# A change to a kernel

A Trainium2 kernel in raw Bass for eight cores. Each change is traced through the code before it is run; then its result is given, and at the end why.

## The inputs

From the reference program:

~~~python
kernel_name = 'mk_adj_resnorm_d1_adj_r2_a68433'
_drawn_inputs = setup_inputs
def setup_inputs(seed: int=0):
    np.random.seed(seed)
    _w = jnp.asarray
    def _rec_inputs():
        import jax
        import jax.numpy as jnp
        _gk = jax.random.key(seed)
        x = 7.22e-05 + 1 * jax.random.normal(jax.random.fold_in(_gk, 1), (3327, 512), jnp.float32)
        _w = (1.0 + jnp.arange(3327, dtype=jnp.float32)) ** (-0.5)
        _w = _w / _w.mean()
        _pij = jnp.clip(0.00480914 * _w[:, None] * _w[None, :], 0.0, 1.0)
        _a = jax.random.uniform(jax.random.fold_in(_gk, 2), (3327, 3327)) < _pij
        adj = _a.astype(jnp.int32)
        return (x, adj)
    x, adj = _rec_inputs()
    def _L0_gnn_setup():
        import jax, jax.numpy as jnp
        import numpy as np
        N, D, O = (4096, 512, 512)
        key = jax.random.key(seed)
        ks = jax.random.split(key, 6)
        s = 1.0 / np.sqrt(D)
        x = jax.random.normal(ks[0], (N, D), dtype=jnp.float32)
        adj = jax.random.randint(ks[1], (N, N), 0, 2, dtype=jnp.int32)
        Wf = jax.random.normal(ks[2], (D, D), dtype=jnp.float32) * s
        Wg = jax.random.normal(ks[3], (D, D), dtype=jnp.float32) * s
        W = jax.random.normal(ks[4], (D, O), dtype=jnp.float32) * s
        bf = jnp.zeros((D,), dtype=jnp.float32)
        bg = jnp.zeros((D,), dtype=jnp.float32)
        bW = jnp.zeros((O,), dtype=jnp.float32)
        return {'x': x, 'adj': adj, 'Wf': Wf, 'bf': bf, 'Wg': Wg, 'bg': bg, 'W': W, 'bW': bW}
    _L0_gnn_all = _L0_gnn_setup()
    _L0_gnn_in = {k: v for k, v in _L0_gnn_all.items() if k in ('Wf', 'bf', 'Wg', 'bg', 'W', 'bW')}
    del _L0_gnn_all
    return {'x': x, 'adj': adj, 'L0_gnn_Wf': _L0_gnn_in['Wf'], 'L0_gnn_bf': _L0_gnn_in['bf'], 'L0_gnn_Wg': _L0_gnn_in['Wg'], 'L0_gnn_bg': _L0_gnn_in['bg'], 'L0_gnn_W': _L0_gnn_in['W'], 'L0_gnn_bW': _L0_gnn_in['bW']}
def setup_inputs(seed=0):
    import zlib
    import numpy as np
    out = dict(_drawn_inputs(seed))
    spreads = {'L0_gnn_bf': (0.0, 0.1), 'L0_gnn_bg': (0.0, 0.46), 'L0_gnn_bW': (0.0, 0.1)}
    factors = {}
    for name, (base, spread) in spreads.items():
        noise = np.random.default_rng([zlib.crc32(name.encode()), seed]).standard_normal(out[name].shape)
        drawn = base * np.exp(spread * noise) if base else spread * noise
        out[name] = jnp.asarray(drawn.astype(out[name].dtype))
    for name, factor in factors.items():
        out[name] = (out[name] * factor).astype(out[name].dtype)
    return out
~~~

## The kernel

This version passes the check below. Parts that the changes do not touch are left out, as marked.

~~~python
from contextlib import ExitStack
import concourse.bass as bass
from concourse import mybir
ALU = mybir.AluOpType
ACT = mybir.ActivationFunctionType
AX = mybir.AxisListType
F32 = mybir.dt.float32
F16 = mybir.dt.float16
BF16 = mybir.dt.bfloat16
I32 = mybir.dt.int32
RED_MAX = bass.bass_isa.ReduceOp.max
NCORES = 8
P = 128
EPS = 1e-5
TOP = 14
PSCALE = float(2 ** TOP)
MASKED = float(2.0 ** 126)
PAD_BIAS = -1e30
LEAST_MAX = float(2.0 ** -30)
EXPONENT_BITS = 0x7F800000
HALF_BIAS = float(127 << 22)
SCALE_BITS = float((TOP + 2 * 127) << 23)
def gnn_kernel(nc, xq, xT, x_nat, adjT, x_rows, Wf, bf_cols, WgT, bg_cols, W, bW, out):
    KC, NQ = xq.shape[1:]
    T, D = x_nat.shape[1:]
    HQ = NQ // 2
    QT = HQ // 2
    ROWS = [min(P, NQ - i * P) for i in range(-(-NQ // P))]
    NR = len(ROWS)
    NPAIR = T // 2
    assert NQ == 4 * QT and NR == 4 and ROWS[-1] < P and T % 2 == 0 and KC * P == D
    SUM_GROWTH = 2.0 ** -12
    assert T * P < 2 ** 12
# ... lines 34 to 39 stand in the diff
    END_GROUPS = (4, 2, 2)
    END_TILES = sum(END_GROUPS)
    START_TILES = 12
    TAIL_TILES = 4
    Y_CUT = D // 2
    WARM_UP = 6
    HALVES = ((0, HQ), (HQ, NQ))
    FULL = (T - END_TILES) // 2
    units = [(2 * p, 2, 0, NQ) for p in range(FULL)]
# ... lines 49 to 55 left out
    soft += [(a, 2, 0, NQ) for a in range(START_TILES, T, 2)]
# ... lines 57 to 61 left out
    with ExitStack() as ctx:
        def sb(name, shape, dt):
            return ctx.enter_context(nc.sbuf_tensor(name, shape, dt))
        def sem(name):
            return ctx.enter_context(nc.semaphore(name))
# ... lines 67 to 74 stand in the diff
        att = S[:, :, :].rearrange("p t n -> p (t n)").bitcast(F16).rearrange("p (t h s n) -> p t h s n", t=T, h=2, s=2)
        adj_t = sb("adj_t", [P, ADJ_RING, 2, NQ], I32)
        sign = sb("sign", [P, SIGN_RING, 2 * NQ], BF16)
        v32 = sb("v32", [P, V_RING, 2, D], F32)
        qs = sb("qs", [P, 2, KC, NQ], F16)
        nb = sb("nb", [P, NQ], F32)
        top = sb("top", [P, 2, NQ], F32)
        total = sb("total", [P, 2, NQ], F32)
        row = sb("row", [P, NQ], F32)
        fold = sb("fold", [P, 2, HQ], F32)
        m_all = sb("m_all", [P, NQ], F32)
        ident = sb("ident", [P, P], F32)
        ones = sb("ones", [P, P], F32)
# ... lines 88 to 90 left out
        Wf_s = in_S(0, KC, D)
        WgT_s = in_S(KC * D, KC, D)
        xq_s = in_S(2 * KC * D, KC, NQ)
        f32 = in_S(2 * KC * D + KC * NQ, KC, NQ)
        fbg = in_S(2 * KC * D + 2 * KC * NQ, 1, NQ)[:, 0, :]
        xs_flat = xs[:, 0:2 * FULL, :, :].rearrange("p t s d -> p (t s d)").bitcast(F32)
        E_SIZE = 2 * NQ
        E = xs_flat[:, 0:E_RING * E_SIZE].rearrange("p (r n) -> p r n", r=E_RING)
        W_AT = E_RING * E_SIZE
        W_n = xs_flat[:, W_AT:W_AT + KC * D].rearrange("p (c d) -> p c d", c=KC)
        Ws = xs_flat[:, W_AT + KC * D:W_AT + 2 * KC * D].bitcast(F16).rearrange("p (s c d) -> p s c d", s=2, c=KC)
        Y_AT = W_AT + 2 * KC * D
        y = xs_flat[:, Y_AT:Y_AT + NR * D].rearrange("p (h d) -> p h d", h=NR)
        bWs = xs_flat[:, Y_AT + NR * D:Y_AT + (NR + 1) * D]
        u_s = qs
        Y_PARTS = [(i, 0, D, bank) for i, bank in enumerate((0, 1, 4))] + [(3, 0, Y_CUT, 5), (3, Y_CUT, D, 2)]
        bf_c = sb("bf_c", [P, KC], F32)
        bg_c = sb("bg_c", [P, KC], F32)
# ... lines 109 to 120 stand in the diff
        table_loaded = sb("table_loaded", [P, 1], F32)
        top_col = sb("top_col", [P, NQ // QT], F32)
        fin = sb("fin", [P, 6, NR], F32)
        RECIPROCAL, FACTOR, VARIANCE, RSTD, MINUS_MEAN, SHIFT = range(6)
        bn6 = sb("bn6", [P, len(Y_PARTS), 6], F32)
        bn2 = sb("bn2", [P, NR, 2], F32)
        ps = ctx.enter_context(nc.psum_tensor("ps", [P, 8, 512], F32))
        F_BANK, Q_BANK, NB_BANK = 0, 4, 0
        U_BANKS, SUM_BANK = (2, 3, 6, 7), 5
        TURN_BANK, MAX_BANK = (6, 4), (7, 5)
        f_in = [sem(f"f_in{k}") for k in range(KC)]
        wf0_in = [sem(f"wf0_in{h}") for h in range(2)]
        wg_in = [sem(f"wg_in{k}") for k in range(KC)]
        biases_in, w_in, bW_in, y_in = sem("biases_in"), sem("w_in"), sem("bW_in"), sem("y_in")
        x_in = [sem(f"x_in{n}") for n in range(NX)]
        adj_in = [sem(f"adj_in{n}") for n in range(ADJ_RING)]
        v_in = [sem(f"v_in{n}") for n in range(V_RING)]
# ... lines 138 to 147 stand in the diff
        v_scaled, v_hi, v_lo_early, v_lo = sem("v_scaled"), sem("v_hi"), sem("v_lo_early"), sem("v_lo")
        scores_done, evacuated, sign_ready, masked = (sem("scores_done"), sem("evacuated"), sem("sign_ready"),
                                                      sem("masked"))
        topped, folded, row_top, turned = sem("topped"), sem("folded"), sem("row_top"), sem("turned")
        col_ready, spread, m_ready = sem("col_ready"), sem("spread"), sem("m_ready")
        lowered, lowered_early, exp_done = sem("lowered"), sem("lowered_early"), sem("exp_done")
        att_hi, att_lo = sem("att_hi"), sem("att_lo")
        summed, row_total, sum_done, factor_ready = sem("summed"), sem("row_total"), sem("sum_done"), sem("factor_ready")
        W_hi, W_lo, u_done, u_hi, u_lo = sem("W_hi"), sem("W_lo"), sem("u_done"), sem("u_hi"), sem("u_lo")
        y_biased, y_done, y_ready = sem("y_biased"), sem("y_done"), sem("y_ready")
# ... lines 158 to 167 stand in the diff
            return len([end for end in GROUP_PAIRS if end <= pair])
        def stats_of(g):
            a, b = XGROUPS[g]
            return (X_STAT + a if g else X0_STAT), X_STAT + b
        def slot_of(u):
            a, n, lo, hi = units[u]
            bank = 2 * ((u + 1) % SLOTS)
            flat = ps[:, bank:bank + 2, :].rearrange("p b n -> p (b n)")
            return flat.rearrange("p (t n) -> p t n", t=1024 // (512 if hi - lo == NQ else 256))[:, 0:n, 0:hi - lo]
# ... lines 177 to 182 left out
        def spread_over(vec, unit):
            a, n, lo, hi = unit
            return vec[:, lo:hi].unsqueeze(1).to_broadcast([P, n, hi - lo])
# ... lines 186 to 191 left out
        def adj_slot(pair):
            return (pair - NPAIR) % ADJ_RING
# ... lines 194 to 206 left out
        def _(sp):
# ... lines 208 to 211 left out
            for k in range(KC):
                sp.dma_start(WgT_s[:, k, :], WgT[:, k, :]).then_inc(wg_in[k], 16)
# ... lines 214 to 219 left out
            for n, (a, b) in enumerate(XPIECES):
# ... lines 221 to 223 left out
                sp.dma_start(x_all[:, a:b, :], xT[:, a:b, :]).then_inc(x_in[n], 16)
# ... lines 225 to 231 left out
            for pair in range(ADJ_RING, NPAIR):
# ... lines 233 to 237 left out
            sp.dma_start(W_n, W).then_inc(w_in, 16)
            for i, n in enumerate(ROWS):
                sp.dma_start(y[0:n, i, :], x_rows[i * P:i * P + n, :]).then_inc(y_in, 16)
            sp.dma_start(bWs, bW.rearrange("(a d) -> a d", a=1).to_broadcast([P, D])).then_inc(bW_in, 16)
            for pair in range(V_RING + V_EARLY, NPAIR):
# ... lines 243 to 247 left out
        @block.gpsimd
        def _(pool):
            nc.gpsimd.memset(ident[:, :], 0.0).then_inc(ident_zeroed, 1)
            pool.wait_ge(ident_zeroed, 1)
            nc.gpsimd.affine_select(out=ident[:, :], in_=ident[:, :], compare_op=ALU.not_equal, fill=1.0, base=0,
# ... lines 253 to 287 stand in the diff
                nc.gpsimd.tensor_tensor(V[:, tiles, 1, :], v32[:, pair % V_RING, :, :], V[:, tiles, 0, :],
                                        ALU.subtract).then_inc(v_lo_early, 1)
            pool.wait_ge(m_ready, 1)
            for n in POOL_LOWERS:
                lower(nc.gpsimd, n).then_inc(lowered_early, 1)
            for n, unit in enumerate(soft):
                a, _, lo, hi = unit
                e = ring(E, n % E_RING, unit)
                pool.wait_ge(exp_done, n + 1)
                if a == 0:
                    nc.gpsimd.tensor_copy(total[:, :, lo:hi], e).then_inc(summed, 1)
                else:
                    pool.wait_ge(summed, n)
# ... lines 301 to 307 stand in the diff
                                    ALU.add).then_inc(y_biased, 1)
            short = slice(0, ROWS[-1])
            nc.gpsimd.tensor_tensor(y[short, NR - 1, :], y[short, NR - 1, :], bWs[short, :], ALU.add).then_inc(y_biased, 1)
            for i, n in enumerate(ROWS):
                pool.wait_ge(variance_ready, i + 1)
                nc.gpsimd.tensor_tensor(fin[0:n, RSTD, i:i + 1], fin[0:n, VARIANCE, i:i + 1], neg_half[0:n, :],
                                        ALU.pow).then_inc(rstd_ready, 1)
                if i < NR - 1:
                    pool.wait_ge(rstd_ready, i + 1)
                    nc.gpsimd.tensor_tensor(fin[:, SHIFT, i:i + 1], fin[:, MINUS_MEAN, i:i + 1],
                                            fin[:, RSTD, i:i + 1], ALU.mult).then_inc(shift_ready, 1)
        @block.scalar
        def _(act):
            for h in range(2):
                columns = slice(h * D // 2, (h + 1) * D // 2)
                act.dma_start(Wf_s[:, 0, columns], Wf[:, 0, columns]).then_inc(wf0_in[h], 16)
            act.dma_start(bf_c[:, :], bf_cols).then_inc(biases_in, 16)
# ... lines 325 to 328 left out
            def x_scale(pair):
                act.wait_ge(x_scaled, group_of(pair) + 1)
                tiles = slice(2 * pair, 2 * pair + 2)
                nc.scalar.activation(x_all[:, tiles, :], x_all[:, tiles, :], ACT.Copy,
                                     scale=col(sX[group_of(pair)])).then_inc(xs_scaled, 1)
            def x_high(pair):
                act.wait_ge(xs_scaled, pair + 1)
                tiles = slice(2 * pair, 2 * pair + 2)
                nc.scalar.copy(xs[:, tiles, 0, :], x_all[:, tiles, :]).then_inc(xs_hi, 1)
            def x_split(pair):
                x_scale(pair)
                x_high(pair)
            def x_bound(n):
                a, b = XPIECES[n]
                act.wait_ge(x_in[n], 16)
                first = (a - XPIECES[ACT_PIECES][0]) * D
                nc.scalar.activation(spare[:, first:first + (b - a) * D], x_all[:, a:b, :].rearrange("p t d -> p (t d)"),
                                     ACT.Square, accum_out=stats[:, X_STAT + n:X_STAT + n + 1]).then_inc(x_bounds, 1)
            def v_split(pair):
# ... lines 348 to 351 left out
                if pair < V_EARLY:
                    nc.scalar.activation(x, x, ACT.Copy, scale=col(sV)).then_inc(v_scaled, 1)
                    act.wait_ge(v_scaled, pair + 1)
                    nc.scalar.copy(hi, x).then_inc(v_hi, 1)
                else:
                    nc.scalar.activation(hi, x, ACT.Copy, scale=col(sV)).then_inc(v_hi, 1)
# ... lines 358 to 368 left out
            def copy_max(h):
                act.wait_ge(spread, h + 1)
                lo, hi = HALVES[h]
                nc.scalar.copy(m_all[:, lo:hi], ps[:, MAX_BANK[h], 0:HQ]).then_inc(m_ready, 1)
            def f_bias(m):
# ... lines 374 to 398 stand in the diff
            for n in range(ACT_PIECES, NX):
                x_bound(n)
            act.wait_ge(x_bounds, NX - ACT_PIECES)
            next_v, next_x = 0, GROUP_PAIRS[1]
            for u in range(2, NU):
                for _ in range(2 if u in X_TWICE else 1):
                    if next_x < NPAIR:
                        x_split(next_x)
# ... lines 407 to 413 left out
            def soften(n):
# ... lines 415 to 421 left out
                if a + tiles < T:
                    last = nc.scalar.activation(e, s, ACT.Exp)
                else:
                    nc.scalar.activation(e[:, 0:tiles - 1, :], s[:, 0:tiles - 1, :], ACT.Exp)
                    last = nc.scalar.activation(e[:, tiles - 1, :], s[:, tiles - 1, :], ACT.Exp, bias=pad_bias[:, :])
                last.then_inc(exp_done, 1)
                act.wait_ge(exp_done, n + 1)
                nc.scalar.activation(weights(unit, 0), halved(e, unit), ACT.Copy, scale=PSCALE).then_inc(att_hi, 1)
# ... lines 430 to 434 left out
            for n in range(SPLIT_SOFT, NS):
                soften(n)
                if n >= V_SOFT and next_v < NPAIR:
# ... lines 438 to 440 left out
            nc.scalar.activation(Ws[:, 0, :, :], W_n, ACT.Copy, scale=col(sW)).then_inc(W_hi, 1)
            for c in range(KC):
                act.wait_ge(u_done, c + 1)
                nc.scalar.activation(u_s[:, 0, c, :], ps[:, U_BANKS[c], 0:NQ], ACT.Copy,
                                     scale=SUM_GROWTH / PSCALE).then_inc(u_hi, 1)
            for i in range(NR - 1):
                act.wait_ge(shift_ready, i + 1)
                nc.scalar.activation(y[:, i, :], y[:, i, :], ACT.Identity, bias=fin[:, SHIFT, i:i + 1],
                                     scale=fin[:, RSTD, i:i + 1]).then_inc(out_ready, 1)
        @block.vector
        def _(dve):
            links = [0]
            def link(ins):
                links[0] += 1
                ins.then_inc(prep, 1)
                dve.wait_ge(prep, links[0])
            def amax(k, src):
                return nc.vector.tensor_reduce(stats[:, k:k + 1], src, AX.X if len(src.shape) == 2 else AX.XY, ALU.max,
# ... lines 459 to 472 stand in the diff
                return amax(X_STAT + n, x_all[:, a:b, :])
            def v_low(pair):
                dve.wait_ge(v_hi, pair + 1)
                tiles = slice(2 * pair, 2 * pair + 2)
                nc.vector.scalar_tensor_tensor(V[:, tiles, 1, :], v32[:, pair % V_RING, :, :], col(sV),
# ... lines 478 to 501 stand in the diff
            for k in range(KC):
                dve.wait_ge(f_in[k], 32 if k else 16)
                amax(XQ_STAT + k, xq_s[:, k, :])
                if k == 0:
                    for h in range(2):
# ... lines 507 to 554 stand in the diff
            for k in range(1, KC):
# ... lines 556 to 564 stand in the diff
                nc.vector.scalar_tensor_tensor(tiles_of(S, unit), slot_of(u), col(kX[group_of(unit[0] // 2)]),
                                               spread_over(nb, unit), ALU.mult, ALU.max).then_inc(evacuated, 1)
            def mask(u):
                unit = units[u]
                dve.wait_ge(evacuated, u + 1)
                dve.wait_ge(sign_ready, u + 1)
                nc.vector.scalar_tensor_tensor(tiles_of(S, unit), ring(sign, u % SIGN_RING, unit), MASKED, tiles_of(S, unit),
                                               ALU.mult, ALU.min).then_inc(masked, 1)
            tops = [0]
            def raise_top(u):
                a, n, lo, hi = units[u]
                dve.wait_ge(masked, u + 1)
                for b in range(a, a + n, 2):
                    if u == 0:
                        nc.vector.tensor_copy(top[:, :, lo:hi], S[:, b:b + 2, lo:hi]).then_inc(topped, 1)
                    else:
                        dve.wait_ge(topped, tops[0])
                        nc.vector.tensor_tensor(top[:, :, lo:hi], top[:, :, lo:hi], S[:, b:b + 2, lo:hi],
                                                ALU.max).then_inc(topped, 1)
                    tops[0] += 1
# ... lines 585 to 592 left out
            def max_column(h):
                dve.wait_ge(turned, h + 1)
                nc.vector.tensor_reduce(top_col[0:QT, 2 * h:2 * h + 2],
                                        ps[0:QT, TURN_BANK[h], 0:2 * P].rearrange("p (h n) -> p h n", h=2), AX.X,
# ... lines 597 to 599 left out
            def some_v():
                if next_v[0] < NPAIR:
# ... lines 602 to 605 left out
                lower(nc.vector, n).then_inc(lowered, 1)
            def weights_low(n):
                unit = soft[n]
                dve.wait_ge(att_hi, n + 1)
                nc.vector.scalar_tensor_tensor(weights(unit, 1), halved(ring(E, n % E_RING, unit), unit), PSCALE,
# ... lines 611 to 632 stand in the diff
            lower_unit(0)
            lower_unit(1)
            lower_unit(2)
            weights_low(0)
            mask(NU - 3)
# ... lines 638 to 640 left out
            mask(NU - 2)
            raise_top(NU - 3)
            evacuate(NU - 1)
            weights_low(3)
            mask(NU - 1)
            raise_top(NU - 2)
# ... lines 647 to 652 left out
            for n in range(SPLIT_SOFT, NS):
                if n + 1 < NS:
                    lower_unit(n + 1)
                weights_low(n)
                if n >= V_SOFT:
# ... lines 658 to 665 stand in the diff
            link(nc.vector.reciprocal(col(out_unit), col(out_unit)))
            dve.wait_ge(W_hi, 1)
            nc.vector.scalar_tensor_tensor(Ws[:, 1, :, :], W_n, col(sW), Ws[:, 0, :, :], ALU.mult,
                                           ALU.subtract).then_inc(W_lo, 1)
            for c in range(KC):
                dve.wait_ge(u_hi, c + 1)
                nc.vector.scalar_tensor_tensor(u_s[:, 1, c, :], ps[:, U_BANKS[c], 0:NQ], SUM_GROWTH / PSCALE,
                                               u_s[:, 0, c, :], ALU.mult, ALU.subtract).then_inc(u_lo, 1)
            dve.wait_ge(sum_done, 1)
            for n, tiles in ((P, slice(0, NR - 1)), (ROWS[-1], slice(NR - 1, NR))):
                link(nc.vector.reciprocal(fin[0:n, RECIPROCAL, tiles], ps[0:n, SUM_BANK, tiles]))
                nc.vector.tensor_scalar(fin[0:n, FACTOR, tiles], fin[0:n, RECIPROCAL, tiles], sc[0:n, out_unit:out_unit + 1],
                                        None, ALU.mult).then_inc(factor_ready, 1)
            dve.wait_ge(y_biased, 2)
            dve.wait_ge(factor_ready, 2)
            def residual(part):
# ... lines 682 to 684 left out
                nc.vector.scalar_tensor_tensor(y[0:n, i, lo:hi], ps[0:n, bank, 0:hi - lo], fin[0:n, FACTOR, i:i + 1],
                                               y[0:n, i, lo:hi], ALU.mult, ALU.add).then_inc(y_ready, 1)
# ... lines 687 to 694 left out
            def variance(i):
                dve.wait_ge(mean_ready, i + 1)
                n = ROWS[i]
                if i < NR - 1:
                    nc.vector.tensor_scalar(fin[0:n, MINUS_MEAN, i:i + 1], bn2[0:n, i, 0:1], -1.0, None, ALU.mult)
                nc.vector.tensor_scalar(fin[0:n, VARIANCE, i:i + 1], bn2[0:n, i, 1:2], EPS, None,
                                        ALU.add).then_inc(variance_ready, 1)
# ... lines 702 to 717 left out
            nc.vector.tensor_scalar(y[0:n, LAST, :], y[0:n, LAST, :], bn2[0:n, LAST, 0:1], fin[0:n, RSTD, LAST:LAST + 1],
                                    ALU.subtract, ALU.mult).then_inc(last_out_ready, 1)
        @block.tensor
        def _(pe):
            pe.wait_ge(ones_ready, 1)
            for _ in range(WARM_UP):
                nc.tensor.matmul(ps[:, Q_BANK, 0:P], ones[:, :], ones[:, :], start=True, stop=True)
            for k, m in [(0, m) for m in range(KC)] + [(k, m) for m in range(KC) for k in range(1, KC)]:
                pe.wait_ge(f_in[k], 32 if k else 16)
                if k == 0:
                    pe.wait_ge(wf0_in[2 * m // KC], 16)
                last = nc.tensor.matmul(ps[:, F_BANK + m, 0:NQ], Wf_s[:, k, m * P:(m + 1) * P], xq_s[:, k, :],
# ... lines 730 to 746 stand in the diff
                dst = slot_of(u)
                if first == 0:
                    pe.wait_ge(xs_lo, (a + n) // 2)
                    if u >= SLOTS:
                        pe.wait_ge(evacuated, u - SLOTS + 1)
                for j in range(first, last_tile):
                    for k in range(KC):
                        x_hi, x_lo = (xs[:, a + j, s, k * P:(k + 1) * P] for s in range(2))
                        q_high, q_rest = (qs[:, s, k, lo:hi] for s in range(2))
                        if u == 0 and j == 0:
                            pe.wait_ge(q_hi, k + 1)
                        nc.tensor.matmul(dst[:, j, :], x_hi, q_high, start=(k == 0), stop=False)
                        nc.tensor.matmul(dst[:, j, :], x_lo, q_high, start=False, stop=False)
                        if u == 0 and j == 0:
                            pe.wait_ge(q_lo, k + 1)
                        last = nc.tensor.matmul(dst[:, j, :], x_hi, q_rest, start=False, stop=(k == KC - 1))
                if last_tile == n:
                    last.then_inc(scores_done, 1)
            def turn_max(h):
                pe.wait_ge(row_top, h + 1)
                for g in range(2):
                    start = HALVES[h][0] + g * QT
                    last = nc.tensor.transpose(ps[0:QT, TURN_BANK[h], g * P:(g + 1) * P], row[:, start:start + QT], ident[:, :])
                last.then_inc(turned, 1)
            def spread_max(h):
                pe.wait_ge(col_ready, h + 1)
                for g in range(2):
                    k = 2 * h + g
                    last = nc.tensor.transpose(ps[:, MAX_BANK[h], g * QT:(g + 1) * QT],
                                               top_col[0:QT, k:k + 1].to_broadcast([QT, P]), ident[0:QT, 0:QT])
                last.then_inc(spread, 1)
            def attend(t, lo, hi, n, chunks=range(KC)):
# ... lines 779 to 781 left out
                w_hi, w_lo = (att[:, t, h, s, :] for s in range(2))
                for c in chunks:
                    dst = ps[:, U_BANKS[c], lo:hi].rearrange("p (h n) -> p h n", n=HQ)
                    x_hi, x_lo = (V[:, t, s, c * P:(c + 1) * P] for s in range(2))
                    nc.tensor.matmul(dst, x_hi, w_hi, start=(t == 0 and lo == 0), stop=False)
                    nc.tensor.matmul(dst, x_hi, w_lo, start=False, stop=False)
                    last = nc.tensor.matmul(dst, x_lo, w_hi, start=False, stop=(t == T - 1))
                return last
# ... lines 790 to 804 stand in the diff
                elif u != LAST_UNIT[0] + 2:
                    scores(u)
            for t in range(START_TILES):
                attend(t, *HALVES[0], t // 2)
                if t == START_TILES - 6:
                    turn_max(1)
                if t == START_TILES - 5:
                    spread_max(1)
            for t in range(START_TILES):
                attend(t, *HALVES[1], SPLIT_SOFT + t // 2)
# ... lines 815 to 821 stand in the diff
            pe.wait_ge(row_total, 1)
            for i, n in enumerate(ROWS):
                last = nc.tensor.matmul(ps[0:n, SUM_BANK, i:i + 1], row[:, i * P:i * P + n], ones[:, 0:1],
                                        start=True, stop=True)
            last.then_inc(sum_done, 1)
            pe.wait_ge(W_lo, 1)
            for i, lo, hi, bank in Y_PARTS:
# ... lines 829 to 831 left out
                dst = ps[0:ROWS[i], bank, 0:hi - lo]
                for k in range(KC):
                    pe.wait_ge(u_lo, k + 1)
                    u_hi_k, u_lo_k = (u_s[:, s, k, rows] for s in range(2))
                    nc.tensor.matmul(dst, u_hi_k, Ws[:, 0, k, lo:hi], start=(k == 0), stop=False)
                    nc.tensor.matmul(dst, u_hi_k, Ws[:, 1, k, lo:hi], start=False, stop=False)
                    last = nc.tensor.matmul(dst, u_lo_k, Ws[:, 0, k, lo:hi], start=False, stop=(k == KC - 1))
                last.then_inc(y_done, 1)
def build_program(nc, shapes, out_shape):
    args = [nc.dram_tensor(name, shape, I32 if name == "adjT" else F32, kind="ExternalInput").ap()
# ... lines 842 to 880 left out
~~~

## The check

Each version is built for the chip and then run in the instruction-level simulator with its race detector on. The run must end, and the outputs must be finite and agree with the reference within bounds. A version can fail by a data race, a semaphore race, a deadlock, NaN or inf, wrong values, a read of memory that it has not written, or a refusal by the build. The simulator fills memory that was never written with NaN and refuses most reads of bytes that still belong to an earlier tile.

## Change 1, to the kernel above

~~~diff
--- before.py
+++ after.py
@@ -34,6 +34,10 @@
     XPIECES = [(0, 4), (4, 8), (8, 12), (12, 16), (16, 20), (20, 24), (24, T)]
     XGROUPS = [(0, 1), (1, 2), (2, 4), (4, len(XPIECES))]
     NG = len(XGROUPS)
+    JOIN_WIDTH = (4,) + (1,) * (NG + 1)
+    JOIN_BANKS = ((0, 1), (2, 3), (0, 1), (0, 1), (6, 7), (0, 1))
+    NJ = len(JOIN_WIDTH)
+    W_JOIN = NJ - 1
     GROUP_PAIRS = [XPIECES[b - 1][1] // 2 for _, b in XGROUPS]
     ACT_PIECES = 5
     ADJ_RING, SIGN_RING, V_RING, E_RING, SLOTS = 4, 3, 3, 3, 3
@@ -67,8 +71,6 @@
         xs = sb("xs", [P, T, 2, D], F16)
         V = sb("V", [P, T, 2, D], F16)
         xs_late = xs[:, T - 8:T, :, :].rearrange("p t s d -> p (t s d)")
-        Wg_s = xs_late[:, 0:2 * KC * D].rearrange("p (s c d) -> p s c d", s=2, c=KC)
-        f_s = xs_late[:, 2 * KC * D:2 * KC * (D + NQ)].rearrange("p (s c n) -> p s c n", s=2, c=KC)
         spare = xs_late.bitcast(F32)
         x_all = V[:, :, :, :].rearrange("p t s d -> p t (s d)").bitcast(F32)
         S = sb("S", [P, T, NQ], F32)
@@ -109,12 +111,11 @@
         neg_bg = sb("neg_bg", [P, KC], F32)
         NX = len(XPIECES)
         X0_STAT, X_STAT = 0, 1
-        XQ_STAT, WF_STAT, BF_STAT = (X_STAT + NX + i * KC for i in range(3))
-        WG_STAT = BF_STAT + 1
-        W_STAT = WG_STAT + KC
-        NSTAT = W_STAT + 1
+        XQ_STAT, WF_STAT, WG_STAT = (X_STAT + NX + i * KC for i in range(3))
+        NSTAT = WG_STAT + KC
         stats = sb("stats", [P, NSTAT], F32)
-        stats_all = sb("stats_all", [P, NSTAT], F32)
+        peak = sb("peak", [P, NJ, 4], F32)
+        peak_row = sb("peak_row", [4, NJ], F32)
         sc = sb("sc", [P, 32], F32)
         pad_bias = sb("pad_bias", [P, 1], F32)
         neg_half = sb("neg_half", [P, 1], F32)
@@ -138,10 +139,10 @@
         ident_zeroed, ident_ready, ones_ready, half_ready = (sem("ident_zeroed"), sem("ident_ready"),
                                                              sem("ones_ready"), sem("half_ready"))
         nbg_ready, fbg_ready, f_done, f_ready = sem("nbg_ready"), sem("fbg_ready"), sem("f_done"), sem("f_ready")
-        f_bound, f_scaled, f_hi, f_lo = sem("f_bound"), sem("f_scaled"), sem("f_hi"), sem("f_lo")
-        wg_scaled, wg_hi, wg_lo = sem("wg_scaled"), sem("wg_hi"), sem("wg_lo")
         q_done, q_hi, q_lo, nb_done, nb_ready = sem("q_done"), sem("q_hi"), sem("q_lo"), sem("nb_done"), sem("nb_ready")
-        stats_ready, stats_joined, x_bounds, prep = sem("stats_ready"), sem("stats_joined"), sem("x_bounds"), sem("prep")
+        peak_ready, peak_turned, peak_joined, peak_spread = (sem("peak_ready"), sem("peak_turned"), sem("peak_joined"),
+                                                             sem("peak_spread"))
+        x_bounds, prep = sem("x_bounds"), sem("prep")
         x_scaled, q_scaled, w_scaled = sem("x_scaled"), sem("q_scaled"), sem("w_scaled")
         v_scale_ready = sem("v_scale_ready")
         xs_scaled, xs_hi, xs_lo = sem("xs_scaled"), sem("xs_hi"), sem("xs_lo")
@@ -158,10 +159,10 @@
         bn_done, mean_ready, variance_ready = sem("bn_done"), sem("mean_ready"), sem("variance_ready")
         rstd_ready, shift_ready = sem("rstd_ready"), sem("shift_ready")
         out_ready, last_out_ready, stored = sem("out_ready"), sem("last_out_ready"), sem("stored")
-        mXq, mWf, mWg, mF, mQ, mW = range(6)
-        sWg, sF, sQ, sW, sV = range(6, 11)
-        mX, sX, kX = (range(11 + i * NG, 11 + (i + 1) * NG) for i in range(3))
-        kQ, out_unit, exponent = (11 + 3 * NG + i for i in range(3))
+        mXq, mWf, mWg, mBf, mF, mQ, mW = range(7)
+        sQ, sW, sV = range(7, 10)
+        mX, sX, kX = (range(10 + i * NG, 10 + (i + 1) * NG) for i in range(3))
+        out_unit, exponent = (10 + 3 * NG + i for i in range(2))
         def col(k):
             return sc[:, k:k + 1]
         def group_of(pair):
@@ -253,35 +254,13 @@
                                     pattern=[[-1, P]], channel_multiplier=1).then_inc(ident_ready, 1)
             nc.gpsimd.memset(neg_half[:, :], -0.5).then_inc(half_ready, 1)
             pool.wait_ge(half_ready, 1)
-            def join(n, a, b):
-                pool.wait_ge(stats_ready, n + 1)
-                nc.gpsimd.partition_all_reduce(stats_all[:, a:b], stats[:, a:b], P, RED_MAX).then_inc(stats_joined, 1)
             def x_low(pair):
                 pool.wait_ge(xs_hi, pair + 1)
                 tiles = slice(2 * pair, 2 * pair + 2)
                 nc.gpsimd.tensor_tensor(xs[:, tiles, 1, :], x_all[:, tiles, :], xs[:, tiles, 0, :],
                                         ALU.subtract).then_inc(xs_lo, 1)
-            join(0, XQ_STAT, BF_STAT + 1)
-            join(1, WG_STAT, WG_STAT + KC)
-            def wg_low(k):
-                pool.wait_ge(wg_hi, k + 1)
-                nc.gpsimd.tensor_tensor(Wg_s[:, 1, k, :], WgT_s[:, k, :], Wg_s[:, 0, k, :], ALU.subtract).then_inc(wg_lo, 1)
-            for k in range(KC - 1):
-                wg_low(k)
-            join(2, *stats_of(0))
-            wg_low(KC - 1)
-            x_low(0)
-            join(3, *stats_of(1))
-            for pair in range(1, GROUP_PAIRS[1]):
+            for pair in range(NPAIR):
                 x_low(pair)
-            for g in range(2, NG):
-                if g < NG - 1:
-                    join(g + 2, *stats_of(g))
-                for pair in range(GROUP_PAIRS[g - 1], GROUP_PAIRS[g]):
-                    x_low(pair)
-                    if pair == GROUP_PAIRS[NG - 2] - 2:
-                        pool.wait_ge(x_bounds, NX - ACT_PIECES)
-                        join(NG + 1, *stats_of(NG - 1))
             for pair in range(V_EARLY):
                 pool.wait_ge(v_hi, pair + 1)
                 tiles = slice(2 * pair, 2 * pair + 2)
@@ -301,7 +280,6 @@
                     nc.gpsimd.tensor_tensor(total[:, :, lo:hi], total[:, :, lo:hi], e, ALU.add).then_inc(summed, 1)
             pool.wait_ge(summed, NS)
             nc.gpsimd.tensor_tensor(row[:, :], total[:, 0, :], total[:, 1, :], ALU.add).then_inc(row_total, 1)
-            join(NG + 2, W_STAT, W_STAT + 1)
             pool.wait_ge(y_in, 16 * NR)
             pool.wait_ge(bW_in, 16)
             nc.gpsimd.tensor_tensor(y[:, 0:NR - 1, :], y[:, 0:NR - 1, :], bWs.unsqueeze(1).to_broadcast([P, NR - 1, D]),
@@ -374,25 +352,17 @@
                 act.wait_ge(f_done, m + 1)
                 nc.scalar.activation(f32[:, m, :], ps[:, F_BANK + m, 0:NQ], ACT.Identity,
                                      bias=bf_c[:, m:m + 1]).then_inc(f_ready, 1)
-            f_bias(0)
-            f_bias(1)
             for m in range(KC):
-                if m >= 2:
-                    f_bias(m)
-                act.wait_ge(wg_scaled, m + 1)
-                nc.scalar.copy(Wg_s[:, 0, m, :], WgT_s[:, m, :]).then_inc(wg_hi, 1)
-                act.wait_ge(f_ready, m + 1)
-                nc.scalar.activation(f_s[:, 0, m, :], f32[:, m, :], ACT.Copy, scale=col(sF)).then_inc(f_hi, 1)
+                f_bias(m)
             x_high(0)
-            x_scale(1)
+            x_split(1)
+            for pair in range(GROUP_PAIRS[0], GROUP_PAIRS[1]):
+                x_split(pair)
             act.wait_ge(q_scaled, 1)
             for m in range(KC):
                 act.wait_ge(q_done, m + 1)
-                nc.scalar.activation(qs[:, 0, m, :], ps[:, Q_BANK + m, 0:NQ], ACT.Copy, scale=col(kQ)).then_inc(q_hi, 1)
-            x_high(1)
+                nc.scalar.activation(qs[:, 0, m, :], ps[:, Q_BANK + m, 0:NQ], ACT.Copy, scale=col(sQ)).then_inc(q_hi, 1)
             edge_sign(0)
-            for pair in range(GROUP_PAIRS[0], GROUP_PAIRS[1]):
-                x_split(pair)
             act.wait_ge(nb_done, 1)
             nc.scalar.copy(nb[:, :], ps[:, NB_BANK, 0:NQ]).then_inc(nb_ready, 1)
             edge_sign(1)
@@ -459,14 +429,19 @@
                                                apply_absolute_value=True)
             def scale_of(dst, maximum, n=1):
                 bounds = sc[:, maximum:maximum + n]
-                link(nc.vector.tensor_scalar(bounds, bounds, LEAST_MAX, None, ALU.max))
                 exponents = sc[:, exponent:exponent + n].bitcast(I32)
                 link(nc.vector.tensor_scalar(exponents, bounds.bitcast(I32), EXPONENT_BITS, None, ALU.bitwise_and))
                 return nc.vector.tensor_scalar(sc[:, dst:dst + n].bitcast(I32), exponents, -1.0, SCALE_BITS, ALU.mult,
                                                ALU.add)
-            def joined(n, dst, a, b):
-                dve.wait_ge(stats_joined, n + 1)
-                link(nc.vector.tensor_reduce(col(dst), stats_all[:, a:b], AX.X, ALU.max))
+            def peak_over_partitions(n):
+                dve.wait_ge(peak_turned, n + 1)
+                w = JOIN_WIDTH[n]
+                nc.vector.tensor_reduce(peak_row[0:w, n:n + 1], ps[0:w, JOIN_BANKS[n][0], 0:P], AX.X,
+                                        ALU.max).then_inc(peak_joined, 1)
+            def take_peak(n, dst):
+                dve.wait_ge(peak_spread, n + 1)
+                w = JOIN_WIDTH[n]
+                link(nc.vector.tensor_scalar(sc[:, dst:dst + w], ps[:, JOIN_BANKS[n][1], 0:w], LEAST_MAX, None, ALU.max))
             def x_max(n):
                 a, b = XPIECES[n]
                 dve.wait_ge(x_in[n], 16)
@@ -478,24 +453,23 @@
                                                V[:, tiles, 0, :], ALU.mult, ALU.subtract).then_inc(v_lo, 1)
             def q_low(m):
                 dve.wait_ge(q_hi, m + 1)
-                nc.vector.scalar_tensor_tensor(qs[:, 1, m, :], ps[:, Q_BANK + m, 0:NQ], col(kQ), qs[:, 0, m, :],
+                nc.vector.scalar_tensor_tensor(qs[:, 1, m, :], ps[:, Q_BANK + m, 0:NQ], col(sQ), qs[:, 0, m, :],
                                                ALU.mult, ALU.subtract).then_inc(q_lo, 1)
             def unscale(dst, s, t):
                 link(nc.vector.tensor_tensor(col(dst), col(s), col(t), ALU.mult))
                 link(nc.vector.reciprocal(col(dst), col(dst)))
-            def x_group(g):
+            def x_peak(g):
                 if XGROUPS[g][1] == NX:
-                    dve.wait_ge(stats_joined, g + 3)
-                    sums = stats_all[:, X_STAT + ACT_PIECES:X_STAT + NX].bitcast(I32)
+                    dve.wait_ge(x_bounds, NX - ACT_PIECES)
+                    sums = stats[:, X_STAT + ACT_PIECES:X_STAT + NX].bitcast(I32)
                     link(nc.vector.tensor_scalar(sums, sums, 1, None, ALU.logical_shift_right))
                     link(nc.vector.tensor_scalar(sums, sums, HALF_BIAS, None, ALU.add))
-                joined(g + 2, mX[g], *stats_of(g))
+                a, b = stats_of(g)
+                nc.vector.tensor_reduce(peak[:, g + 1, 0:1], stats[:, a:b], AX.X, ALU.max).then_inc(peak_ready, 1)
+            def x_group(g):
+                take_peak(g + 1, mX[g])
                 scale_of(sX[g], mX[g]).then_inc(x_scaled, 1)
                 dve.wait_ge(x_scaled, g + 1)
-            def f_low(m):
-                dve.wait_ge(f_hi, m + 1)
-                nc.vector.scalar_tensor_tensor(f_s[:, 1, m, :], f32[:, m, :], col(sF), f_s[:, 0, m, :], ALU.mult,
-                                               ALU.subtract).then_inc(f_lo, 1)
             nc.vector.memset(ones[:, :], 1.0).then_inc(ones_ready, 1)
             dve.wait_ge(ident_ready, 1)
             nc.vector.tensor_scalar(pad_bias[:, :], ident[:, P - 1:P], PAD_BIAS, None, ALU.mult)
@@ -507,48 +481,35 @@
                         dve.wait_ge(wf0_in[h], 16)
                 amax(WF_STAT + k, Wf_s[:, k, :])
             dve.wait_ge(biases_in, 32)
-            amax(BF_STAT, bf_c[:, :]).then_inc(stats_ready, 1)
             nc.vector.tensor_scalar(neg_bg[:, :], bg_c[:, :], -1.0, None, ALU.mult).then_inc(nbg_ready, 1)
             for k in range(KC):
                 dve.wait_ge(wg_in[k], 16)
-                last = amax(WG_STAT + k, WgT_s[:, k, :])
-                if k == KC - 1:
-                    last.then_inc(stats_ready, 1)
-                if k == 1:
-                    dve.wait_ge(stats_joined, 1)
-                    nc.vector.tensor_reduce(sc[:, mXq:mXq + 2], stats_all[:, XQ_STAT:BF_STAT].rearrange(
-                        "p (g c) -> p g c", c=KC), AX.X, ALU.max).then_inc(f_bound, 1)
-                elif k == 2:
-                    dve.wait_ge(f_bound, 1)
-                    nc.vector.tensor_scalar(col(mF), col(mXq), col(mWf), float(D), ALU.mult, ALU.mult).then_inc(f_bound, 1)
-                elif k == 3:
-                    dve.wait_ge(f_bound, 2)
-                    nc.vector.tensor_tensor(col(mF), col(mF), stats_all[:, BF_STAT:BF_STAT + 1], ALU.add).then_inc(f_bound, 1)
-            dve.wait_ge(f_bound, 3)
-            joined(1, mWg, WG_STAT, WG_STAT + KC)
-            link(nc.vector.tensor_scalar(col(mQ), col(mF), col(mWg), float(D), ALU.mult, ALU.mult))
-            scale_of(sWg, mWg, 3).then_inc(f_scaled, 1)
-            dve.wait_ge(f_scaled, 1)
-            for k in range(KC):
-                nc.vector.tensor_scalar(WgT_s[:, k, :], WgT_s[:, k, :], col(sWg), None, ALU.mult).then_inc(wg_scaled, 1)
-            unscale(kQ, sWg, sF)
-            nc.vector.tensor_tensor(col(kQ), col(kQ), col(sQ), ALU.mult).then_inc(q_scaled, 1)
-            f_low(0)
+                amax(WG_STAT + k, WgT_s[:, k, :])
+            link(nc.vector.tensor_reduce(peak[:, 0, 3:4], bf_c[:, :], AX.X, ALU.max, apply_absolute_value=True))
+            nc.vector.tensor_reduce(peak[:, 0, 0:3], stats[:, XQ_STAT:NSTAT].rearrange("p (g c) -> p g c", c=KC), AX.X,
+                                    ALU.max).then_inc(peak_ready, 1)
             assert XGROUPS[0][1] == 1 and XGROUPS[1] == (1, 2)
             first, end = XPIECES[0]
             dve.wait_ge(x_in[0], 16)
             amax(X_STAT, x_all[:, first:end // 2, :])
-            f_low(1)
-            amax(X0_STAT, x_all[:, end // 2:end, :]).then_inc(stats_ready, 1)
-            f_low(2)
+            link(amax(X0_STAT, x_all[:, end // 2:end, :]))
+            x_peak(0)
+            peak_over_partitions(0)
+            take_peak(0, mXq)
+            link(nc.vector.tensor_scalar(col(mF), col(mXq), col(mWf), float(D), ALU.mult, ALU.mult))
+            link(nc.vector.tensor_tensor(col(mF), col(mF), col(mBf), ALU.add))
+            link(nc.vector.tensor_scalar(col(mQ), col(mF), col(mWg), float(D), ALU.mult, ALU.mult))
+            scale_of(sQ, mQ).then_inc(q_scaled, 1)
+            dve.wait_ge(q_scaled, 1)
+            peak_over_partitions(1)
             x_group(0)
             nc.vector.tensor_scalar(x_all[:, 0:2, :], x_all[:, 0:2, :], col(sX[0]), None, ALU.mult).then_inc(xs_scaled, 1)
-            f_low(3)
-            x_max(1).then_inc(stats_ready, 1)
-            dve.wait_ge(q_scaled, 1)
-            for m in range(KC):
-                q_low(m)
+            unscale(kX[0], sQ, sX[0])
+            link(x_max(1))
+            x_peak(1)
+            peak_over_partitions(2)
             x_group(1)
+            unscale(kX[1], sQ, sX[1])
             dve.wait_ge(f_ready, KC)
             dve.wait_ge(nbg_ready, 1)
             nc.vector.tensor_scalar(fbg, f32[:, 0, :], neg_bg[:, 0:1], None, ALU.mult).then_inc(fbg_ready, 1)
@@ -556,9 +517,14 @@
                 dve.wait_ge(fbg_ready, k)
                 nc.vector.scalar_tensor_tensor(fbg, f32[:, k, :], neg_bg[:, k:k + 1], fbg, ALU.mult,
                                                ALU.add).then_inc(fbg_ready, 1)
-            unscale(kX[0], sQ, sX[0])
-            unscale(kX[1], sQ, sX[1])
             x_max(2)
+            for m in range(KC):
+                q_low(m)
+            link(x_max(3))
+            x_peak(2)
+            peak_over_partitions(3)
+            x_group(2)
+            unscale(kX[2], sQ, sX[2])
             def evacuate(u):
                 unit = units[u]
                 dve.wait_ge(scores_done, u + 1)
@@ -611,22 +577,20 @@
                                                weights(unit, 0), ALU.mult, ALU.subtract).then_inc(att_lo, 1)
             for u in range(LAST_UNIT[0] + 1):
                 evacuate(u)
-                if u < ACT_PIECES - 3:
-                    last = x_max(u + 3)
-                    if u + 4 == XGROUPS[2][1] or u + 4 == ACT_PIECES:
-                        last.then_inc(stats_ready, 1)
-                if u == ACT_PIECES - 2:
+                if u == 1:
+                    link(x_max(4))
+                    x_peak(3)
+                if u > 1:
+                    raise_top(u - 1)
+                mask(u)
+                if u == 0:
+                    raise_top(u)
+                if u == 2:
+                    peak_over_partitions(4)
                     x_group(3)
                     unscale(kX[3], sQ, sX[3])
                     nc.vector.tensor_reduce(col(sV), sc[:, sX[0]:sX[0] + NG], AX.X, ALU.min).then_inc(v_scale_ready, 1)
                     dve.wait_ge(v_scale_ready, 1)
-                if u > 1:
-                    raise_top(u - 1)
-                mask(u)
-                if u == 0:
-                    x_group(2)
-                    unscale(kX[2], sQ, sX[2])
-                    raise_top(u)
             fold_max(0)
             max_column(0)
             evacuate(NU - 3)
@@ -658,8 +622,10 @@
                     some_v()
                 if n == NS - 3:
                     dve.wait_ge(w_in, 16)
-                    amax(W_STAT, W_n).then_inc(stats_ready, 1)
-            joined(NG + 2, mW, W_STAT, W_STAT + 1)
+                    nc.vector.tensor_reduce(peak[:, W_JOIN, 0:1], W_n, AX.XY, ALU.max,
+                                            apply_absolute_value=True).then_inc(peak_ready, 1)
+            peak_over_partitions(W_JOIN)
+            take_peak(W_JOIN, mW)
             scale_of(sW, mW).then_inc(w_scaled, 1)
             dve.wait_ge(w_scaled, 1)
             link(nc.vector.tensor_scalar(col(out_unit), col(sV), col(sW), SUM_GROWTH, ALU.mult, ALU.mult))
@@ -730,17 +696,41 @@
                                         start=(k == 0), stop=(k == KC - 1))
                 if k == KC - 1:
                     last.then_inc(f_done, 1)
+            def turn_peak(n):
+                pe.wait_ge(peak_ready, n + 1)
+                w = JOIN_WIDTH[n]
+                nc.tensor.transpose(ps[0:w, JOIN_BANKS[n][0], 0:P], peak[:, n, 0:w], ident[:, :]).then_inc(peak_turned, 1)
+            def spread_peak(n):
+                pe.wait_ge(peak_joined, n + 1)
+                w = JOIN_WIDTH[n]
+                nc.tensor.transpose(ps[:, JOIN_BANKS[n][1], 0:w], peak_row[0:w, n:n + 1].to_broadcast([w, P]),
+                                    ident[0:w, 0:w]).then_inc(peak_spread, 1)
+            def q_part(k, m):
+                last = nc.tensor.matmul(ps[:, Q_BANK + m, 0:NQ], WgT_s[:, k, m * P:(m + 1) * P], f32[:, k, :],
+                                        start=(k == 0), stop=(k == KC - 1))
+                if k == KC - 1:
+                    last.then_inc(q_done, 1)
+            pe.wait_ge(ident_ready, 1)
             for k in range(KC):
-                pe.wait_ge(wg_lo, k + 1)
-                pe.wait_ge(f_lo, k + 1)
+                pe.wait_ge(wg_in[k], 16)
+                pe.wait_ge(f_ready, k + 1)
+                if k == 2:
+                    pe.wait_ge(f_ready, KC)
                 for m in range(KC):
-                    w_hi, w_lo = (Wg_s[:, h, k, m * P:(m + 1) * P] for h in range(2))
-                    dst = ps[:, Q_BANK + m, 0:NQ]
-                    nc.tensor.matmul(dst, w_hi, f_s[:, 0, k, :], start=(k == 0), stop=False)
-                    nc.tensor.matmul(dst, w_hi, f_s[:, 1, k, :], start=False, stop=False)
-                    last = nc.tensor.matmul(dst, w_lo, f_s[:, 0, k, :], start=False, stop=(k == KC - 1))
-                    if k == KC - 1:
-                        last.then_inc(q_done, 1)
+                    q_part(k, m)
+                    if (k, m) == (0, 1):
+                        pe.wait_ge(f_ready, 2)
+                        turn_peak(0)
+                    if (k, m) == (0, 3):
+                        spread_peak(0)
+                    if (k, m) == (2, 0):
+                        turn_peak(1)
+                    if (k, m) == (2, 1):
+                        spread_peak(1)
+                    if (k, m) == (3, 2):
+                        turn_peak(2)
+                    if (k, m) == (3, 3):
+                        spread_peak(2)
             def scores(u, first=0, last_tile=None):
                 a, n, lo, hi = units[u]
                 last_tile = n if last_tile is None else last_tile
@@ -790,15 +780,26 @@
             for u in range(NU):
                 if u == SLOTS - 1:
                     pe.wait_ge(nb_ready, 1)
+                    pe.wait_ge(x_scaled, 3)
                 if u == LAST_UNIT[0] + 1:
-                    pe.wait_ge(ident_ready, 1)
                     scores(u)
                     turn_max(0)
                     scores(u + 1, 0, 1)
                     spread_max(0)
                     scores(u + 1, 1)
+                elif u == 0:
+                    scores(u)
+                    turn_peak(3)
+                elif u == 2:
+                    scores(u)
+                    turn_peak(4)
+                elif u == 3:
+                    scores(u, 0, 1)
+                    spread_peak(4)
+                    scores(u, 1)
                 elif u == 1:
                     scores(u, 0, 1)
+                    spread_peak(3)
                     pe.wait_ge(fbg_ready, KC)
                     nc.tensor.matmul(ps[:, NB_BANK, 0:NQ], ones[:, :], fbg, start=True, stop=True).then_inc(nb_done, 1)
                     scores(u, 1)
@@ -815,7 +816,10 @@
             FIRST_FULL = 2 * SPLIT_SOFT - START_TILES // 2
             for t in range(START_TILES, T - TAIL_TILES):
                 attend(t, 0, NQ, FIRST_FULL + t // 2)
+            turn_peak(W_JOIN)
             for c in range(KC):
+                if c == 1:
+                    spread_peak(W_JOIN)
                 for t in range(T - TAIL_TILES, T):
                     last = attend(t, 0, NQ, FIRST_FULL + t // 2, [c])
                 last.then_inc(u_done, 1)
~~~

### Trace

1. The diff, hunk by hunk.
- Constants: JOIN_WIDTH (4,1,1,1,1,1), JOIN_BANKS, NJ=6, W_JOIN=5.
- SBUF: Wg_s and f_s leave xs_late; stats_all goes; peak [128,6,4] and peak_row [4,6] arrive; BF_STAT and W_STAT go.
- Semaphores: peak_ready/turned/joined/spread replace stats_ready/joined and the f and wg split sets; the sc columns are renumbered.
- Pool: joins and wg_low go; x_low runs over all pairs.
- ACT: f_bias four times, x_split for pairs 1 to 3, then q_hi with sQ.
- DVE: maxima go through peak_over_partitions, take_peak and x_peak; q_low and x_group move.
- PE: turn_peak, spread_peak, an fp32 q_part, and joins placed inside scores and the attend tail.

2. Sizes. NQ=416, T=26, KC=4, NPAIR=13, NX=7, NG=4. GROUP_PAIRS is [2,4,8,13]. sc: seven m columns 0..6, sQ..sV 7..9, mX 10..13, sX 14..17, kX 18..21, out_unit 22, exponent 23, below 32. The SBUF change is tens of bytes.

3. Are the new operands legal? `nc.tensor.transpose(ps[0:w, ...], peak[:, n, 0:w], ident[:, :])` has K=128 and output [w,128], the shape pattern of turn_max. The spread is [w,128] with `ident[0:w, 0:w]` into [128,w], fp32 throughout. PSUM outputs start at partition 0. DVE reads one PSUM input per instruction. q_part is fp32 by fp32, N=416, one bank, start at k==0 and stop at k==3 for each of banks 4..7.

4. Contents of join 0. `stats[:, XQ_STAT:NSTAT]` grouped by KC gives Xq, Wf, Wg in peak columns 0..2; bf goes to column 3 under a link. take_peak(0, mXq) fills sc 0..3 as mXq, mWf, mWg, mBf. The order matches. LEAST_MAX moved from scale_of into take_peak, so it covers every raw maximum; mQ is a product of such values and stays positive. Can `exponent` be rewritten while the previous scale_of still reads it? Each scale_of is followed by a wait on q_scaled, x_scaled or w_scaled.

5. peak_ready order on DVE: join 0 first, then x_peak(0) 2, x_peak(1) 3, x_peak(2) 4, x_peak(3) 5, W 6. PE turns 0,1,2 in q, 3 after scores(0), 4 after scores(2), 5 in the tail; spreads follow in the same order. Indices and counts agree.

6. Banks in the q phase. Join 0 writes bank 0 after `pe.wait_ge(f_ready, 2)`, so ACT has read banks 0 and 1. Join 1 writes banks 2 and 3 at k=2, after `pe.wait_ge(f_ready, KC)`. Join 2 reuses 0 and 1: the read of bank 0 is covered by peak_joined>=1 in spread_peak(0), and take_peak(0) is linked before peak_ready reaches 3. Q accumulates in banks 4..7, so a transpose's cleared bits, a whole bank by the Trainium skill's PSUM page, touch no open group.

7. scores(0) takes banks 2 and 3. Could it overwrite join 1's result before take_peak(1) reads it? It waits xs_lo>=1. That needs Pool x_low(0), ACT x_high(0), and xs_scaled from DVE, issued after x_group(0) has linked take_peak(1). Ordered.

8. scores(1) takes banks 4 and 5; scores(0) has waited q_lo up to 4, so q_hi and q_low are finished there, and in 6 and 7 too. Join 3: turn_peak(3) writes bank 0 after peak_ready>=4; take_peak(2) was linked earlier. spread_peak(3) waits peak_joined>=4, so the bank-0 read is over before the NB matmul writes bank 0. For u=2, slot banks 0 and 1: `nb_ready` covers ACT's read of bank 0, and the added `pe.wait_ge(x_scaled, 3)` covers take_peak(3) in bank 1.

9. Join 4 uses banks 6 and 7, outside slots 0..5. turn_max(0) comes much later on PE, after peak_joined>=5; spread_max(0) into bank 7 waits col_ready, issued by DVE after the linked take_peak(4). Join 5 uses banks 0 and 1: peak_ready>=6 follows every evacuate on DVE. U_BANKS are 2,3,6,7, so the open attend groups keep their bits. y into banks 0 and 1 waits W_lo, after take_peak(5).

10. Deadlock around q. PE at (0,3) waits for DVE's join 0, which needs input DMAs and peak_turned>=1. At (2,1) PE needs DVE's peak_over_partitions(1). At (3,2) it needs x_max(1). Up to x_group(1) DVE needs from ACT only its first DMAs and, through PE, the f_ready of f_bias, and ACT issues all of these before it stands in x_split(2). ACT stands in x_split(2) on x_scaled>=2 before q_hi, and that needs only spread_peak(2), on PE ahead of scores. Clear. The SP waits around the x loads are left out and stay unjudged.

11. Deadlock in the first scores. DVE runs q_low, which needs q_hi, then peak_over_partitions(3), which needs turn_peak(3) after scores(0); that waits xs_lo>=1 and q_lo>=4, both available. take_peak(3) needs scores(1,0,1): xs_lo>=2, from ACT x_split(1), which only needs x_scaled>=1. The NB matmul needs fbg_ready>=4, issued before on DVE. Where DVE waits for nb_ready is not printed; any place after x_group(2) is satisfied by this order.

12. Join 4. x_peak(3), at u=1 after evacuate(1), needs x_bounds>=2; ACT reaches x_bound after nb and edge_sign(1), which need no DVE work at u=1. DVE at u=2 does mask(2), needing edge_sign(2). ACT splits at most two pairs in that trip, 4 and 5, with x_scaled>=3 already given. Then take_peak(4) needs scores(3,0,1): xs_lo>=4 and evacuated>=1, both past. x_scaled 4 follows, before pair 8 is required by scores(8). kX[3] is first read at u=8. No cycle.

13. Are the sums shifted before the cross-partition maximum correct? Halving the bits and adding HALF_BIAS is monotone, up to fp32 rounding of the integer add, so it may precede the maximum; both steps are linked, and x_bounds covers ACT's writes.

14. W join. attend up to t=21 needs soft index 16 (FIRST_FULL 6 + 10, taking SPLIT_SOFT as 6). DVE issues the W peak at n=NS-3=16 and needs nothing from PE there. spread_peak(5) at c==1 follows the c=0 tail, needing indices 17 and 18, which DVE finishes before peak_over_partitions(5). No cycle.

15. Overlaid SBUF. WgT_s and f32 lie in S; PE now reads both in q_part. Evacuations start after scores_done>=1, and q_done reached DVE through q_hi. `spare` loses its earlier tenants, so x_bound gains freedom. x_low covers pairs 0..12 once. xs_scaled: DVE's 1 precedes ACT's 2, since x_high(0) waits for 1. The tensor ident is covered by the moved `pe.wait_ge(ident_ready, 1)`, ahead of every transpose.

16. Values. q is now unscaled fp32 in PSUM; q_hi and q_low both multiply by sQ, and kX=1/(sQ·sX) is unchanged in meaning. mQ is near 6e4, so no overflow. The raise_top order stays 0, 1, 2 and so on.

17. Weighing. No fault followed from the printed lines. The riskiest access is the reuse of banks 0 and 1 by join 3, NB and unit 2, closed by `pe.wait_ge(x_scaled, 3)` together with nb_ready. The remaining doubt is in omitted SP and DVE waits. The forecast is that the version passes.

Verdict before the run: it passes the check (chance of passing: 86 in 100).

### Result

The version passed the check. It also gave the right result on a Trainium2 chip.

## Why change 1 passed

A near version failed with a data race:

~~~text
RaceCondition: Single-core race (core 0)
WRITE(sc) without proper synchronization with prior op READ(sc) which is Activation instruction #37, but this WRITE is only synchronized with Activation instructions through #28.
Prior Instruction I-331 : ACT Activation wait:S[x_scaled]>=4 out=[dt.float32@V_set+8192:[[13312, 128], [1, 1024]]] in=[dt.float32@V_set+8192:[[13312, 128], [1, 1024]], 0, dt.float32@sc_set+17:[[32, 128], [1, 1]], 0] func=ActivationFunctionType.Copy  update:S[xs_scaled]++1
[cut]
~~~

From that version to this one:

~~~diff
--- before.py
+++ after.py
@@ -581,8 +581,4 @@
                     link(x_max(4))
                     x_peak(3)
-                if u == 3:
-                    peak_over_partitions(4)
-                    x_group(3)
-                    unscale(kX[3], sQ, sX[3])
                 if u > 1:
                     raise_top(u - 1)
~~~

Change 1 passes because each join turns, spreads and is consumed once, and PE writes a reused bank only after its last reader. The easiest place to break was banks 0 and 1: join 3 uses them after join 2, then the NB matmul takes bank 0, then unit 2 takes both. `pe.wait_ge(x_scaled, 3)` puts unit 2 after `take_peak(3, ...)`, and `nb_ready` puts it after ACT's copy of bank 0.

The near version shows a second condition: a scale must not be written again, without a wait for its readers, once `x_scaled` has released them. Its extra block under `u == 3` ran `x_group(3)` a second time, after the one under `u == 2`. Nothing blocked the repeat, since `peak_turned` and `peak_spread` had already reached 5.

I-331 waits `x_scaled` >= 4 and reads sc column 17, which is `sX[3]`; its data starts at offset 8192, tile 16, the first tile of pair 8. DVE was ordered only behind Activation #28, and the reader is #37. The message names a write of sc without its column. Of the writes in the extra block (columns 13, 23, 17 and 21), only the repeated `scale_of(sX[g], mX[g])` reaches the reader's column 17, and removing that block removed the race.

The rule comes from the message: a write needs an order after an earlier engine's read. With one call under `u == 2`, all readers wait for that write and no later write of column 17 exists.

The trace in hindsight. Steps 6 to 9 decided it: they order every reuse of the join banks, and step 12 places join 4 at u=2 without a cycle. Step 4 tested rewriting only for `exponent`; it did not ask whether a scale column is rewritten under ACT's readers, the hazard the near version met. In this version `x_group(3)` is called once, so that hazard is absent.

Steps 11 and 12 rested partly on unprinted lines (`edge_sign`, the place of DVE's `nb_ready` wait), and step 14 took SPLIT_SOFT as 6. Step 10 left the SP waits unjudged. The pass settles those doubts for deadlock in the simulator, and the stated chip run agrees on the result.

To carry over. When a change moves a block that computes a published scale to another loop trip, check that the old copy is gone: a repeat passes its already met waits silently and rewrites the column while released readers use it.
